# A change to a kernel

A Trainium2 kernel in raw Bass. Each change is traced through the code before it is run; then its result is given, and at the end why.

## The inputs

The reference program's inputs, by name, type and shape:

~~~text
x: float32 [3125, 128]
src: int32 [50000]
dst: int32 [50000]
edge_attr_128: float32 [50000, 128]
edge_type_8: int32 [50000]
L0_gnn_weight: float32 [8, 128, 128]
L0_gnn_self_loop_weight: float32 [128, 128]
L0_gnn_bias: float32 [128]
L1_gnn_W_l: float32 [128, 128]
L1_gnn_b_l: float32 [128]
L1_gnn_W_r: float32 [128, 128]
L1_gnn_gamma: float32 [128]
L1_gnn_beta: float32 [128]
L2_gnn_W1: float32 [256, 256]
L2_gnn_b1: float32 [256]
L2_gnn_W2: float32 [512, 128]
L2_gnn_b2: float32 [128]
L3_gnn_u: float32 [64, 128]
L3_gnn_W1a: float32 [256, 512]
L3_gnn_b1a: float32 [512]
L3_gnn_W2a: float32 [512, 128]
L3_gnn_b2a: float32 [128]
L3_gnn_W1u: float32 [384, 512]
L3_gnn_b1u: float32 [512]
L3_gnn_W2u: float32 [512, 128]
L3_gnn_b2u: float32 [128]
L3_gnn_gn_weight: float32 [128]
L3_gnn_gn_bias: float32 [128]
L3_gnn_gn_alpha: float32 [128]
~~~

## The kernel

This version passes the check below. Parts that the changes do not touch are left out, as marked.

~~~python
from contextlib import ExitStack
import concourse.bass as bass
from concourse import mybir
ALU = mybir.AluOpType
ACT = mybir.ActivationFunctionType
F32 = mybir.dt.float32
F16 = mybir.dt.float16
BF16 = mybir.dt.bfloat16
I32 = mybir.dt.int32
AX_X = mybir.AxisListType.X
P = 128
N = 3125
E = 50000
D = 128
R = 8
HID = 4 * D
TILES = (N + P - 1) // P
NP = TILES * P
TAIL = N - (TILES - 1) * P
BANK = 4
CHUNK = 125
U = 4
CHUNKS = E // CHUNK
GROUPS = CHUNKS // U
# ... lines 25 to 46 stand in the diff
    p_table = scratch("p_table", (N, HID))
# ... lines 48 to 54 stand in the diff
        def sem(name):
            return ctx.enter_context(nc.semaphore(name))
        arena = sb("arena", [P, TILES * TILES * P], F16)
# ... lines 58 to 71 stand in the diff
        at3 = [0]
        def late(n):
# ... lines 74 to 82 left out
        src_late = late(CHUNKS)[0:CHUNK, :].bitcast(I32)
        x3T = late(NP)
        hsum = late(TILES * HID).rearrange("p (t h) -> p t h", h=HID)
        rows_p = late(Q * U * HID).rearrange("p (s h) -> p s h", h=HID)
# ... lines 87 to 90 left out
        sT = rows_p.rearrange("p s h -> p (s h)")[:, 4096:4096 + NP]
        s_nodes = hidden.rearrange("p b u h -> p (b u h)")[:, 0:NP].rearrange("p (t d) -> p t d", d=D)
# ... lines 93 to 102 stand in the diff
        split = share[:, 0:TILES * 2 * D].rearrange("p (t s d) -> p t s d", t=TILES, s=2)
        square = share_f[:, 0:NP].rearrange("p (t d) -> p t d", d=D)
        xT_buf = share_f[:, 3200:3712]
        inv_b = share_f[:, 3712:4224]
        z_out = share_f[:, 4224:4736]
# ... lines 108 to 140 stand in the diff
        u_col = sb("u_col", [P, 1])
        b0_b, bl_b, gamma_b, beta_b, b2_b = (sb(n, [P, D]) for n in ("b0_b", "bl_b", "gamma_b", "beta_b", "b2_b"))
        mv = sb("mv", [P, TILES, 2])
        rstd = sb("rstd", [P, TILES])
        inv_deg = sb("inv_deg", [P, TILES])
# ... lines 146 to 163 stand in the diff
            scaled hst_mm hst_evac s_mm s_evac u_mm u_evac o_mm o_taken out_ready out_stored
# ... lines 165 to 177 stand in the diff
        p_stored = [sem(f"p_stored{i}") for i in range(2)]
        edge_loaded = [sem(f"edge_loaded{i}") for i in range(Q)]
        p_gathered = [sem(f"p_gathered{i}") for i in range(Q)]
        p_used = [sem(f"p_used{i}") for i in range(Q)]
        block = ctx.enter_context(nc.Block())
        def span_of(eng, group):
# ... lines 184 to 192 stand in the diff
        @block.sync
        def _(sp):
            def load(dst, src, done):
                sp.dma_start(dst, src).then_inc(done, 16)
            row = lambda name, n: a[name].rearrange("(a n) -> a n", a=1).broadcast_to([P, n])
            load(dst_g, a["dst"].rearrange("(g e) -> g e", e=GE), s["loaded_dst"])
            sp.wait_ge(s["zeroed"], 1)
            load(xT[:, 0:N], a["xT"], s["loaded_w"])
            load(w_rel, a["w_rel"], s["loaded_w"])
# ... lines 202 to 242 stand in the diff
                if full:
                    load(x_grp[g % 2][:, 0:full * D].rearrange("p (t d) -> p t d", d=D),
                         by_tile(a["x"][t0 * P:(t0 + full) * P, :]), x_loaded[g % 2])
                else:
# ... lines 247 to 252 stand in the diff
            load(by_tile(x1_table), val, x1_stored)
            def inv_groups(base):
                for g, (t0, k) in enumerate(NODE_GROUPS):
                    if base + g >= 1:
                        sp.wait_ge(s["dense_taken"], base + g)
# ... lines 258 to 308 left out
            sp.wait_ge(s["out_ready"], 1)
            load(by_tile(out[0:N - TAIL, :]), val3[:, 0:TILES - 1, :], s["out_stored"])
            load(out[N - TAIL:N, :], val3[0:TAIL, TILES - 1, :], s["out_stored"])
            sp.wait_ge(s["out_stored"], 32)
            sp.wait_ge(x2_stored, 16)
            sp.wait_ge(x1_stored, 16)
        @block.gpsimd
# ... lines 316 to 326 stand in the diff
            pool.iota(src_line, pattern=[[1, NP]], base=-MID, channel_multiplier=0,
                      allow_small_or_imprecise_dtypes=True).then_inc(s["consts"], 1)
            pool.memset(ones[:], 1.0).then_inc(s["consts"], 1)
            pool.memset(zero16[:], 0.0).then_inc(s["consts"], 1)
            pool.memset(span[:, 2 * GROUPS:], 0).then_inc(s["consts"], 1)
            pool.memset(dst_f[:, CHUNKS:], -1.0).then_inc(s["consts"], 1)
# ... lines 333 to 381 stand in the diff
            sqrt_of(rstd[:], 1)
            for g, (t0, k) in enumerate(NODE_GROUPS):
                act.wait_ge(s["turn_mm"], g + 1)
                if g >= 1:
                    act.wait_ge(s["lin_mm"], g)
                act.copy(xT_buf[:, 0:k * P], ps[2][:, 0:k * P]).then_inc(s["turn_evac"], 1)
# ... lines 388 to 393 stand in the diff
                    act.wait_ge(s["hid_mm"], 2 * g + h + 1)
                    if g >= 1:
# ... lines 396 to 427 left out
            with act.Fori(0, GROUPS // 2) as it:
                for half in range(2):
                    for u in range(U):
                        act.wait_ge(s["pre_done"], it * (2 * U) + (half * U + u + 1))
                        row = hidden[0:CHUNK, half, u, :]
# ... lines 433 to 450 left out
            sqrt_of(rstd[:], 7)
        @block.tensor
# ... lines 453 to 505 stand in the diff
                    with pe.Fori(first + 1, end):
                        n = pe.snap(more, min_val=1, max_val=2 * GROUPS * TILES + 1)
                        pe.wait_ge(s["more_ready"], n)
                        pe.wait_ge(s["more_added"], n)
                        for u in range(U):
# ... lines 511 to 526 stand in the diff
                    pe.wait_ge(s["x_used"], g - 1)
                for i in range(k):
                    ins = mm(ps[3 + g % 2][:, i * P:(i + 1) * P], xT_grp[g % 2][:, i * P:(i + 1) * P], w_self[:],
                             start=True, stop=True)
                ins.then_inc(s["x_mm"], 1)
            pe.wait_ge(s["inv_tr"], 1)
            pe.transpose(ps[7][0:TILES, 0:P], inv_deg[:], ident[:]).then_inc(s["inv_tr"], 1)
# ... lines 534 to 542 left out
            def turn_group(g, base):
                t0, k = NODE_GROUPS[g]
                if base + g >= 1:
                    pe.wait_ge(s["turn_evac"], base + g)
# ... lines 547 to 549 left out
            def column_sums(src, bank, n):
                pe.wait_ge(s["col_ready"], n)
                for t in range(TILES):
# ... lines 553 to 558 stand in the diff
                pe.wait_ge(s["turn_evac"], g + 1)
# ... lines 560 to 631 left out
            def edge_products(it, q, first=False):
                pe.wait_ge(edge_loaded[q], it * 16 + 16)
                for u in range(U):
                    if not first:
                        pe.wait_ge(s["pre_done"], it * (Q * U) + (q * U + u + 1 - U))
                    mm(ps[u][0:CHUNK, :], edge_in[:, q, u * CHUNK:(u + 1) * CHUNK], w1a[:, 1, :],
                       start=True, stop=True).then_inc(s["edge_ready"], 1)
# ... lines 639 to 646 stand in the diff
                ins.then_inc(s["seg_first"], 1)
# ... lines 648 to 702 left out
        def _(dve):
            chain = [0]
            def link(ins):
                chain[0] += 1
                ins.then_inc(s["dve_step"], 1)
                dve.wait_ge(s["dve_step"], chain[0])
            tt, ts, stt = dve.tensor_tensor, dve.tensor_scalar, dve.scalar_tensor_tensor
            def over_tiles(v, n=TILES):
# ... lines 711 to 794 stand in the diff
                        n = dve.snap(more, min_val=1, max_val=2 * GROUPS * TILES + 1)
# ... lines 796 to 813 stand in the diff
                link(ins)
# ... lines 815 to 817 left out
                ts(rstd[:], mv[:, :, 1], LN_EPS, None, ALU.add).then_inc(s["var_ready"], 1)
                dve.wait_ge(s["std_ready"], n_sqrt)
# ... lines 820 to 823 left out
                return ins
# ... lines 825 to 837 stand in the diff
            dve.wait_ge(s["inv_tr"], 2)
            dve.tensor_copy(aggT_buf[0:TILES, 256:256 + P], ps[7][0:TILES, 0:P]).then_inc(s["inv_row"], 1)
            layer_norm(1, val)
            normalise(val).then_inc(s["x1_ready"], 1)
            dve.wait_ge(s["x1_ready"], 1)
            split_rows()
            def dense_taken(g, base):
                t0, k = NODE_GROUPS[g]
                dve.wait_ge(s["dense_mm"], base + g + 1)
# ... lines 847 to 852 stand in the diff
                tt(val[:, t0:t0 + k, :], tiles_of(ps[3], k), over_tiles(bl_b[:], k), ALU.add).then_inc(s["lin_taken"], 1)
            dve.wait_ge(s["inv_stored"], 16)
# ... lines 855 to 950 left out
            def hidden_rows(it, q):
                dve.wait_ge(p_gathered[q], it * (16 * U) + 16 * U)
                for u in range(U):
                    dve.wait_ge(s["edge_ready"], it * (Q * U) + (q * U + u + 1))
                    tt(hidden[0:CHUNK, q % 2, u, :], ps[u][0:CHUNK, :], rows_p[0:CHUNK, q * U + u, :],
                       ALU.add).then_inc(s["pre_done"], 1)
            first, _ = span_of(dve, 0)
            one_hots(first, 0, 0, s["oh_first_ready"])
# ... lines 959 to 970 stand in the diff
            for t in range(TILES):
                dve.wait_ge(s["s_mm"], t + 1)
                stt(s_nodes[:, t, :], b2a_b, has_edge[:, t:t + 1], ps[2 + t % 2][:, 0:D],
                    ALU.mult, ALU.add).then_inc(s["s_evac"], 1)
            for g, (t0, k) in enumerate(NODE_GROUPS):
                dve.wait_ge(s["o_mm"], g + 1)
                tt(val3[:, t0:t0 + k, :], tiles_of(ps[6 + g % 2], k), over_tiles(b2u_b, k), ALU.add).then_inc(s["o_taken"], 1)
# ... lines 978 to 994 left out
EARLY_LOADS = 14
# ... lines 996 to 1025 left out
~~~

## The check

Each version is built for the chip and then run in the instruction-level simulator with its race detector on. The run must end, and the outputs must be finite and agree with the reference within bounds. A version can fail by a data race, a semaphore race, a deadlock, NaN or inf, wrong values, a read of memory that it has not written, or a refusal by the build. The simulator fills memory that was never written with NaN and refuses most reads of bytes that still belong to an earlier tile.

## Change 1, to the kernel above

~~~diff
--- before.py
+++ after.py
@@ -25,22 +25,18 @@
 GE = CHUNK * U
 Q = 4
 ROUNDS = GROUPS // Q
-SUB = 64
-SUBS = NP // SUB
-BLOCKS_A_BANK = 512 // SUB
-CP = 2
-STEPS = CHUNKS // CP
+A_BANKS = (TILES + BANK - 1) // BANK
 MID = NP // 2
 LN_EPS = 1e-5
 ROW_SCALE = 4096.0
-assert CHUNK * CHUNKS == E and ROUNDS * Q * U == CHUNKS and STEPS * CP == CHUNKS and SUBS * SUB == NP
+assert CHUNK * CHUNKS == E and ROUNDS * Q * U == CHUNKS
+assert TILES % BANK == 1 and U % 2 == 0
 assert MID <= 2048 and (D - 1) ** 0.5 * ROW_SCALE < 65504
 NODE_GROUPS = [(g * BANK, min(BANK, TILES - g * BANK)) for g in range((TILES + BANK - 1) // BANK)]
 NG = len(NODE_GROUPS)
 def build(nc, a, out):
     scratch = lambda name, shape, dt=F32: nc.dram_tensor(name, shape, dt, kind="Internal").ap()
-    rel_table = scratch("rel_table", (N * R, D))
-    messages = scratch("messages", (E, D))
+    rel_table = scratch("rel_table", (N * R, 3 * D), BF16)
     x1_table = scratch("x1_table", (NP, D))
     x2_table = scratch("x2_table", (NP, D))
     z_table = scratch("z_table", (NP, D))
@@ -48,7 +44,6 @@
     inv_table = scratch("inv_table", (NP,))
     tile_table = scratch("tile_table", (GROUPS, 2), I32)
     by_tile = lambda table: table.rearrange("(t p) d -> p t d", p=P)
-    messages_v = messages.rearrange("(c p) d -> p c d", p=CHUNK)
     with ExitStack() as ctx:
         def sb(name, shape, dt=F32):
             return ctx.enter_context(nc.sbuf_tensor(name, shape, dt))
@@ -58,14 +53,15 @@
         AT = arena[:, :].rearrange("p (t j n) -> p t j n", t=TILES, j=TILES)
         def in_arena(start_f32, n_f32):
             return arena[:, 2 * start_f32:2 * (start_f32 + n_f32)].bitcast(F32)
-        at = [(TILES - 5) * NP // 2]
+        at = [(TILES - 6) * NP // 2]
         def early(n):
             at[0] += n
             assert at[0] <= TILES * NP // 2
             return in_arena(at[0] - n, n)
         xT = early(NP)
         w_rel = early(R * D)
-        wide = early(2 * R * D).rearrange("p (b n) -> p b n", b=2)
+        rel_parts = early(3 * R * D).bitcast(BF16).rearrange("p (b r s d) -> p b r s d", b=2, r=R, s=3)
+        rel_rest = early(R * D).rearrange("p (h r d) -> p h r d", h=2, d=D)
         src_c = early(CHUNKS)[0:CHUNK, :].bitcast(I32)
         typ_c = early(CHUNKS)[0:CHUNK, :].bitcast(I32)
         dst_c = early(CHUNKS)[0:CHUNK, :].bitcast(I32)
@@ -93,10 +89,9 @@
         hsT = edge_in.rearrange("p q e -> p (q e)")[:, 0:2 * HID].rearrange("p (b h) -> p b h", b=2)
         val3 = hsum.rearrange("p t h -> p (t h)")[:, 0:NP].rearrange("p (t d) -> p t d", d=D)
         share = sb("share", [P, TILES * 3 * D], F16)
-        oh_src = share[0:CHUNK, 0:CP * NP].rearrange("p (u n) -> p u n", u=CP)
-        src_line = share[0:CHUNK, CP * NP:(CP + 1) * NP]
+        oh_src = share[0:CHUNK, 0:2 * NP].bitcast(BF16).rearrange("p (u n) -> p u n", u=2)
+        src_line = share[0:CHUNK, 2 * NP:3 * NP]
         share_f = share[:, :].bitcast(F32)
-        rows_in = share_f[0:CHUNK, 0:Q * U * (D + 4)].rearrange("p (s d) -> p s d", d=D + 4)
         onehot = share_f[0:CHUNK, 2112:2112 + 3 * U * P].rearrange("p (b u n) -> p b u n", b=3, u=U)
         x_grp = [share_f[:, 3648:4160], share_f[:, 0:512]]
         xT_grp = [share_f[:, 4160:4672], share_f[:, 512:1024]]
@@ -108,33 +103,35 @@
         split3 = share[:, :].bitcast(BF16).rearrange("p (t s d) -> p t s d", t=TILES, s=3)
         nodes = sb("nodes", [P, TILES * (D + 4)])
         agg = nodes[:, :].rearrange("p (t d) -> p t d", d=D + 4)
-        val = agg[:, :, 0:D]
-        rows_g = nodes[0:CHUNK, 0:Q * U * D].rearrange("p (s d) -> p s d", d=D)
-        rel_c = nodes[0:CHUNK, 2048:2048 + CHUNKS].bitcast(I32)
-        src_f = nodes[0:CHUNK, 2448:2448 + CHUNKS]
+        deg = agg[:, :, 3]
+        val = agg[:, :, 4:D + 4]
         hT_buf = sb("hT_buf", [P, 2, 512])
         aggT_buf = sb("aggT_buf", [P, 512])
         dst_g = hT_buf[0:GROUPS, 0, 0:GE].bitcast(I32)
         dst_gf = hT_buf[0:GROUPS, 1, 0:GE]
+        rows_g = hT_buf[0:CHUNK, :, :].rearrange("p a n -> p (a n)").bitcast(BF16)[:, 0:U * (3 * D + 2)] \
+            .rearrange("p (u d) -> p u d", u=U)
         col_a = hT_buf[:, 0, 0:D]
         col_b = hT_buf[:, 1, 0:D]
         z_in = hT_buf
         stats = aggT_buf[:, 0:TILES * 6].rearrange("p (t s) -> p t s", s=6)
         z_mid = aggT_buf
+        rel_c = aggT_buf[0:CHUNK, 0:CHUNKS].bitcast(I32)
         dst_f = sb("dst_f", [CHUNK, CHUNKS + U])
-        oh_dst = sb("oh_dst", [CHUNK, CP, SUB], F16)
-        zero16 = sb("zero16", [1, P], F16)
+        oh_dst = sb("oh_dst", [CHUNK, 2, P], BF16)
+        zero16 = sb("zero16", [1, P], BF16)
         idx = sb("idx", [CHUNK, Q, U], I32)
         span = sb("span", [1, 2 * (GROUPS + 1)], I32)
-        sub_span = sb("sub_span", [1, 2 * SUBS], I32)
+        tile_span = sb("tile_span", [1, 2 * TILES], I32)
         lane = sb("lane", [P, P])
-        tile_off = sb("tile_off", [P, SUBS])
+        tile_off = sb("tile_off", [P, TILES])
         ident = sb("ident", [P, P])
         ones = sb("ones", [P, P])
         w_self = sb("w_self", [P, D])
         w_l = sb("w_l", [P, D])
         w_r = sb("w_r", [P, D])
         w1 = sb("w1", [P, 2, 2 * D])
+        src_f = w1[0:CHUNK, :, :].rearrange("p k n -> p (k n)")[:, 0:CHUNKS]
         w2 = sb("w2", [P, 2, 2, D])
         b1_col = sb("b1_col", [P, 2])
         b1u_col = sb("b1u_col", [P, 4])
@@ -146,18 +143,17 @@
         has_edge = sb("has_edge", [P, TILES])
         small = sb("small", [P, TILES])
         u_bias = sb("u_bias", [P, 4])
-        lows = share_f[0:GROUPS, 1024:1028]
-        spans_f = share_f[0:GROUPS, 1032:1034]
+        lows = share_f[0:GROUPS, 1024:1026]
         spans_i = share_f[0:GROUPS, 1036:1038].bitcast(I32)
-        weight_c = share_f[0:GROUPS, 1040:1044]
-        reach = share_f[0:GROUPS, 0:4 * SUBS].rearrange("p (q n) -> p q n", q=2)
-        reach_col = share_f[0:2 * SUBS, 4 * SUBS:4 * SUBS + 1]
-        reach_line = share_f[0:1, 4 * SUBS + 4:6 * SUBS + 4]
+        weight_c = share_f[0:GROUPS, 1040:1042]
+        reach = share_f[0:GROUPS, 0:2 * TILES]
+        reach_col = share_f[0:2 * TILES, 4 * TILES:4 * TILES + 1]
+        reach_line = share_f[0:1, 4 * TILES + 4:6 * TILES + 4]
         ps = [ctx.enter_context(nc.psum_tensor(f"ps{i}", [P, 512], F32)) for i in range(8)]
-        names = """zeroed loaded_w loaded_dst loaded_idx loaded_late loaded_e consts const_step spans_made spans_out
-            spans_in tables_made reach_made reach_tr reach_max reach_row subs_made rel_mm rel_evac_a rel_evac_v
-            idx_copied wait_carried block_done seg_first oh_first_ready first_added more_ready seg_more more_added
-            agg_clear dve_step act_step x_mm x_used var_ready std_ready x1_ready x2_ready inv_tr inv_row inv_stored
+        names = """zeroed loaded_w loaded_dst loaded_idx loaded_late loaded_e loaded_first consts const_step spans_made spans_out
+            spans_in tables_made reach_made reach_tr reach_max reach_row tiles_made rel_mm hi_ready rest_ready mid_ready lo_ready
+            idx_copied idx3_copied wait_carried tile_done bank_taken seg_first oh_first_ready first_added more_ready seg_more more_added
+            a_done dve_step act_step x_mm x_used var_ready std_ready x1_ready x2_ready inv_tr inv_row inv_stored
             split_ready dense_mm dense_taken turn_mm turn_evac lin_mm lin_taken inv_used col_ready col_mm x1_back
             square_done hid_mm hid_evac yz_mm z_evac y_evac split3_ready sum_mm sum_taken x2_loaded max_ready
             lse_ready x3_ready arena_free pre_done relu_done edge_ready p_mm p_evac ub_mm ub_ready hsum_clear
@@ -165,13 +161,9 @@
             xT3_evac turn3_mm z_split x1_used""".split()
         s = {n: sem(n) for n in names}
         rel_stored = [sem(f"rel_stored{i}") for i in range(2)]
-        gathered = [sem(f"gathered{i}") for i in range(Q)]
-        message_out = [sem(f"message_out{i}") for i in range(Q)]
-        message_in = [sem(f"message_in{i}") for i in range(Q)]
-        rows_used = [sem(f"rows_used{i}") for i in range(Q)]
-        oh_ready = [sem(f"oh_ready{i}") for i in range(CP)]
-        oh_used = [sem(f"oh_used{i}") for i in range(CP)]
-        block_taken = [sem(f"block_taken{i}") for i in range(2)]
+        gathered = [sem(f"gathered{i}") for i in range(U)]
+        oh_ready = [sem(f"oh_ready{i}") for i in range(2)]
+        oh_used = [sem(f"oh_used{i}") for i in range(2)]
         x_loaded = [sem(f"x_loaded{i}") for i in range(2)]
         x1_stored, x2_stored, z_stored, inv_loaded = sem("x1_stored"), sem("x2_stored"), sem("z_stored"), sem("inv_loaded")
         z_loaded = [sem(f"z_loaded{i}") for i in range(2)]
@@ -184,9 +176,9 @@
             first = eng.value_load(span[0:1, bass.ds(group * 2, 1)], min_val=0, max_val=TILES - 1)
             end = eng.value_load(span[0:1, bass.ds(group * 2 + 1, 1)], min_val=0, max_val=TILES)
             return first, end
-        def steps_of(eng, blk):
-            first = eng.value_load(sub_span[0:1, bass.ds(blk, 1)], min_val=0, max_val=STEPS - 1)
-            end = eng.value_load(sub_span[0:1, bass.ds(blk + SUBS, 1)], min_val=1, max_val=STEPS)
+        def groups_of(eng, tile):
+            first = eng.value_load(tile_span[0:1, bass.ds(tile, 1)], min_val=0, max_val=GROUPS - 1)
+            end = eng.value_load(tile_span[0:1, bass.ds(tile + TILES, 1)], min_val=1, max_val=GROUPS)
             return first, end
         def tiles_of(bank, k):
             return bank[:, 0:k * P].rearrange("p (t d) -> p t d", d=D)
@@ -202,41 +194,27 @@
             load(src_c, a["src_c"], s["loaded_idx"])
             load(typ_c, a["typ_c"], s["loaded_idx"])
             load(dst_c, a["dst_c"], s["loaded_idx"])
-            early_loads = [(w_self[:], a["w_self"]), (w_l[:], a["w_lT"]), (w_r[:], a["w_rT"]),
+            sp.wait_ge(s["spans_made"], 1)
+            load(tile_table, spans_i, s["spans_out"])
+            sp.wait_ge(s["spans_out"], 16)
+            load(span[:, 0:2 * GROUPS], tile_table.rearrange("(a g) s -> a (g s)", a=1), s["spans_in"])
+            for t in range(TILES):
+                n = P if t < TILES - 1 else TAIL
+                sp.wait_ge(s["lo_ready"], 2 * t + 2)
+                load(rel_table.rearrange("(n r) d -> n (r d)", r=R)[t * P:t * P + n, :],
+                     rel_parts[0:n, t % 2, :, :, :].rearrange("p r s d -> p (r s d)"), rel_stored[t % 2])
+            sp.wait_ge(s["a_done"], 1)
+            early_loads = [(w_self[:], a["w_self"]), (b0_b[:], row("b0", D)), (w_l[:], a["w_lT"]), (w_r[:], a["w_rT"]),
                            (w1[:], a["w1"].rearrange("(k p) n -> p k n", p=P)),
                            (w2[:, :, 0, :], a["w2"][0:2 * D, :].rearrange("(h p) n -> p h n", p=P)),
                            (w2[:, :, 1, :], a["w2"][2 * D:4 * D, :].rearrange("(h p) n -> p h n", p=P)),
                            (b1_col[:], a["b1_col"]), (b1u_col[:], a["b1u_col"]), (u_col[:], a["u_col"]),
-                           (b0_b[:], row("b0", D)), (bl_b[:], row("bl", D)), (gamma_b[:], row("gamma", D)),
+                           (bl_b[:], row("bl", D)), (gamma_b[:], row("gamma", D)),
                            (beta_b[:], row("beta", D)), (b2_b[:], row("b2", D))]
             assert len(early_loads) == EARLY_LOADS
-            for dst, src in early_loads:
-                load(dst, src, s["loaded_e"])
-            sp.wait_ge(s["spans_made"], 1)
-            load(tile_table, spans_i, s["spans_out"])
-            sp.wait_ge(s["spans_out"], 16)
-            load(span[:, 0:2 * GROUPS], tile_table.rearrange("(a g) s -> a (g s)", a=1), s["spans_in"])
-            for t in range(TILES):
-                n = P if t < TILES - 1 else TAIL
-                sp.wait_ge(s["rel_evac_a"], t + 1)
-                sp.wait_ge(s["rel_evac_v"], t + 1)
-                load(rel_table.rearrange("(n r) d -> n (r d)", r=R)[t * P:t * P + n, :], wide[0:n, t % 2, :],
-                     rel_stored[t % 2])
-            with sp.Fori(0, ROUNDS) as it:
-                for q in range(Q):
-                    sp.wait_ge(gathered[q], it * (16 * U) + 16 * U)
-                    load(messages_v[:, bass.ds((it * Q + q) * U, U), :], rows_g[:, q * U:(q + 1) * U, :], message_out[q])
-            for q in range(Q):
-                sp.wait_ge(message_out[q], 16 * ROUNDS)
-            sp.wait_ge(s["agg_clear"], 1)
-            with sp.Fori(0, ROUNDS) as it:
-                for q in range(Q):
-                    sp.wait_ge(rows_used[q], it + 1)
-                    load(rows_in[:, q * U:(q + 1) * U, 0:D], messages_v[:, bass.ds((it * Q + q) * U, U), :], message_in[q])
-            for g, (t0, k) in enumerate(NODE_GROUPS):
-                if g == 1:
-                    for q in range(Q):
-                        sp.wait_ge(rows_used[q], ROUNDS + 1)
+            for dst, src in early_loads[:2]:
+                load(dst, src, s["loaded_first"])
+            for g, (t0, k) in enumerate(NODE_GROUPS):
                 if g >= 2:
                     sp.wait_ge(s["x_used"], g - 1)
                 full = k if t0 + k < TILES else k - 1
@@ -247,6 +225,9 @@
                     load(x_grp[g % 2][0:TAIL, 0:D], a["x"][t0 * P:N, :], x_loaded[g % 2])
                 cols = min(N, (t0 + k) * P) - t0 * P
                 load(xT_grp[g % 2][:, 0:cols], a["xT"][:, t0 * P:t0 * P + cols], x_loaded[g % 2])
+                if g == 1:
+                    for dst, src in early_loads[2:]:
+                        load(dst, src, s["loaded_e"])
             sp.wait_ge(s["inv_row"], 1)
             load(inv_table.rearrange("(t p) -> t p", p=P), aggT_buf[0:TILES, 256:256 + P], s["inv_stored"])
             sp.wait_ge(s["x1_ready"], 1)
@@ -316,11 +297,11 @@
         def _(pool):
             pool.memset(xT[:, N:NP], 0.0).then_inc(s["zeroed"], 1)
             pool.memset(ident[:], 0.0).then_inc(s["const_step"], 1)
-            pool.iota(tile_off[:], pattern=[[SUB, SUBS]], base=0, channel_multiplier=0,
+            pool.iota(tile_off[:], pattern=[[P, TILES]], base=0, channel_multiplier=0,
                       allow_small_or_imprecise_dtypes=True).then_inc(s["consts"], 1)
-            pool.iota(weight_c[:, 0:2], pattern=[[-1, 2]], base=STEPS, channel_multiplier=-2,
+            pool.iota(weight_c[:, 0:1], pattern=[[0, 1]], base=GROUPS, channel_multiplier=-1,
                       allow_small_or_imprecise_dtypes=True).then_inc(s["consts"], 1)
-            pool.iota(weight_c[:, 2:4], pattern=[[1, 2]], base=1, channel_multiplier=2,
+            pool.iota(weight_c[:, 1:2], pattern=[[0, 1]], base=1, channel_multiplier=1,
                       allow_small_or_imprecise_dtypes=True).then_inc(s["consts"], 1)
             pool.iota(lane[:], pattern=[[1, P]], base=0, channel_multiplier=0,
                       allow_small_or_imprecise_dtypes=True).then_inc(s["consts"], 1)
@@ -333,49 +314,76 @@
             pool.wait_ge(s["const_step"], 1)
             pool.affine_select(out=ident[:], in_=ident[:], compare_op=ALU.not_equal, fill=1.0,
                                base=0, pattern=[[-1, P]], channel_multiplier=1).then_inc(s["consts"], 1)
-            def gather_group(q, table, buf, index, it, copies, done):
-                pool.tensor_copy(idx[:, q, :], index[:, bass.ds((it * Q + q) * U, U)]).then_inc(s["idx_copied"], 1)
-                pool.wait_ge(s["idx_copied"], copies + (q + 1) + it * Q)
+            def gather_group(q, table, buf, index, it, done):
+                pool.tensor_copy(idx[:, q, :], index[:, bass.ds((it * Q + q) * U, U)]).then_inc(s["idx3_copied"], 1)
+                pool.wait_ge(s["idx3_copied"], (q + 1) + it * Q)
                 pool.sem_inc(s["wait_carried"], 1)
                 for u in range(U):
                     pool.indirect_dma_start(buf[0:CHUNK, q * U + u, :], None, table,
                                             bass.IndirectOffsetOnAxis(ap=idx[:, q, u:u + 1], axis=0)).then_inc(done[q], 16)
+            for n in range(2 * TILES):
+                pool.wait_ge(s["mid_ready"], n + 1)
+                part = rel_parts[:, (n // 2) % 2, (n % 2) * 4:(n % 2) * 4 + 4, :, :]
+                pool.tensor_tensor(part[:, :, 2, :], rel_rest[:, n % 2], part[:, :, 1, :], ALU.subtract).then_inc(s["lo_ready"], 1)
+            seen = pool.alloc_register("pool_seen")
+            pool.reg_mov(seen, 1)
             pool.wait_ge(s["tables_made"], 3)
+            pool.wait_ge(s["tiles_made"], 1)
+            pool.memset(rows_g[:, :, 1:2], 1.0).then_inc(s["const_step"], 1)
             pool.wait_ge(rel_stored[0], 16 * ((TILES + 1) // 2))
             pool.wait_ge(rel_stored[1], 16 * (TILES // 2))
-            for q in range(Q):
-                gather_group(q, rel_table, rows_g, rel_c, 0, 0, gathered)
-            with pool.Fori(1, ROUNDS) as it:
-                for q in range(Q):
-                    pool.wait_ge(message_out[q], it * 16)
-                    gather_group(q, rel_table, rows_g, rel_c, it, 0, gathered)
+            pool.sem_inc(s["wait_carried"], 1)
+            with pool.Fori(0, TILES) as t:
+                first, end = groups_of(pool, t)
+                with pool.Fori(first, end) as group:
+                    n = pool.snap(seen, min_val=1, max_val=2 * GROUPS * TILES + 1)
+                    for pair in range(2):
+                        pool.wait_ge(oh_used[1], n + pair)
+                        pool.tensor_copy(idx[:, 0, 2 * pair:2 * pair + 2],
+                                         rel_c[:, bass.ds(group * U + 2 * pair, 2)]).then_inc(s["idx_copied"], 1)
+                        pool.wait_ge(s["idx_copied"], n + pair)
+                        pool.sem_inc(s["wait_carried"], 1)
+                        for u in (2 * pair, 2 * pair + 1):
+                            pool.indirect_dma_start(rows_g[:, u, 2:2 + 3 * D], None, rel_table,
+                                                    bass.IndirectOffsetOnAxis(ap=idx[:, 0, u:u + 1], axis=0)).then_inc(gathered[u], 16)
+                    pool.reg_add(seen, seen, 2)
             pool.wait_ge(s["loaded_late"], 16 * LATE_LOADS)
             pool.wait_ge(p_stored[0], 16 * ((TILES + 1) // 2))
             pool.wait_ge(p_stored[1], 16 * (TILES // 2))
             for q in range(Q):
-                gather_group(q, p_table, rows_p, src_late, 0, GROUPS, p_gathered)
+                gather_group(q, p_table, rows_p, src_late, 0, p_gathered)
             with pool.Fori(1, ROUNDS) as it:
                 for q in range(Q):
                     pool.wait_ge(s["pre_done"], it * (Q * U) + ((q + 1) * U - Q * U))
-                    gather_group(q, p_table, rows_p, src_late, it, GROUPS, p_gathered)
+                    gather_group(q, p_table, rows_p, src_late, it, p_gathered)
         @block.scalar
         def _(act):
-            for t in range(TILES):
-                act.wait_ge(s["rel_mm"], t + 1)
+            def mid(n):
+                act.wait_ge(s["rest_ready"], n + 1)
+                part = rel_parts[:, (n // 2) % 2, (n % 2) * 4:(n % 2) * 4 + 4, :, :]
+                act.copy(part[:, :, 1, :], rel_rest[:, n % 2]).then_inc(s["mid_ready"], 1)
+            for n in range(2 * TILES):
+                t = n // 2
+                act.wait_ge(s["rel_mm"], n + 1)
                 if t >= 2:
                     act.wait_ge(rel_stored[t % 2], 16 * (t // 2))
-                act.copy(wide[:, t % 2, 0:512], ps[2 * (t % 2)][:, :]).then_inc(s["rel_evac_a"], 1)
+                part = rel_parts[:, t % 2, (n % 2) * 4:(n % 2) * 4 + 4, :, :]
+                act.copy(part[:, :, 0, :], ps[n % 4][:, :].rearrange("p (r d) -> p r d", d=D)).then_inc(s["hi_ready"], 1)
+                if n >= 1:
+                    mid(n - 1)
+            mid(2 * TILES - 1)
             act.wait_ge(rel_stored[0], 16 * ((TILES + 1) // 2))
             act.wait_ge(rel_stored[1], 16 * (TILES // 2))
             act.wait_ge(s["tables_made"], 3)
             with act.Fori(0, TILES) as t:
-                for par in range(2):
-                    act.wait_ge(s["block_done"], t * 2 + (par + 1))
-                    for b in range(4):
-                        j0, j1 = b * BLOCKS_A_BANK, min(TILES, (b + 1) * BLOCKS_A_BANK)
-                        ins = act.copy(AT[:, bass.ds(t, 1), j0:j1, par * SUB:(par + 1) * SUB].rearrange("p a j n -> p (a j) n"),
-                                       ps[4 * par + b][:, 0:(j1 - j0) * SUB].rearrange("p (j n) -> p j n", n=SUB))
-                    ins.then_inc(block_taken[par], 1)
+                act.wait_ge(s["tile_done"], t + 1)
+                for b in range(A_BANKS):
+                    j0, j1 = b * BANK, min(TILES, (b + 1) * BANK)
+                    ins = act.copy(AT[:, bass.ds(t, 1), j0:j1, :].rearrange("p a j n -> p (a j) n"),
+                                   tiles_of(ps[b], j1 - j0))
+                    if b == A_BANKS - 1:
+                        ins = act.copy(agg[:, bass.ds(t, 1), 3:D + 4].rearrange("p a d -> p (a d)"), ps[b][:, P:P + D + 1])
+                    ins.then_inc(s["bank_taken"], 1)
             def sqrt_of(arr, n):
                 act.wait_ge(s["var_ready"], n)
                 act.activation(arr, arr, ACT.Sqrt).then_inc(s["std_ready"], 1)
@@ -388,6 +396,7 @@
             sqrt_of(small[:], 2)
             sqrt_of(col_b, 3)
             sqrt_of(rstd[:], 4)
+            act.wait_ge(s["loaded_e"], 16 * (EARLY_LOADS - 2))
             def hidden_group(g):
                 t0, k = NODE_GROUPS[g]
                 for h in range(2):
@@ -453,53 +462,53 @@
         def _(pe):
             mm = pe.matmul
             pe.wait_ge(s["loaded_w"], 32)
-            for t in range(TILES):
-                for h, evac in enumerate((s["rel_evac_a"], s["rel_evac_v"])):
-                    if t >= 2:
-                        pe.wait_ge(evac, t - 1)
-                    ins = mm(ps[2 * (t % 2) + h][:, :], xT[:, t * P:(t + 1) * P], w_rel[:, h * 512:(h + 1) * 512],
-                             start=True, stop=True)
-                ins.then_inc(s["rel_mm"], 1)
+            for n in range(2 * TILES):
+                if n >= 4:
+                    pe.wait_ge(s["rest_ready"], n - 3)
+                t, h = n // 2, n % 2
+                mm(ps[n % 4][:, :], xT[:, t * P:(t + 1) * P], w_rel[:, h * 512:(h + 1) * 512],
+                   start=True, stop=True).then_inc(s["rel_mm"], 1)
             pe.wait_ge(s["consts"], 10)
             pe.wait_ge(s["reach_made"], 1)
-            pe.transpose(ps[4][0:2 * SUBS, 0:GROUPS], reach[:, 0, :], ident[0:GROUPS, 0:GROUPS]).then_inc(s["reach_tr"], 1)
+            pe.transpose(ps[4][0:2 * TILES, 0:GROUPS], reach, ident[0:GROUPS, 0:GROUPS]).then_inc(s["reach_tr"], 1)
             pe.wait_ge(s["reach_max"], 1)
-            pe.transpose(ps[5][0:1, 0:2 * SUBS], reach_col, ident[0:2 * SUBS, 0:2 * SUBS]).then_inc(s["reach_row"], 1)
-            steps = pe.alloc_register("pe_steps")
-            pe.reg_mov(steps, 1)
-            pe.wait_ge(s["subs_made"], 1)
-            pe.wait_ge(s["rel_evac_a"], TILES)
-            pe.wait_ge(s["rel_evac_v"], TILES)
+            pe.transpose(ps[5][0:1, 0:2 * TILES], reach_col, ident[0:2 * TILES, 0:2 * TILES]).then_inc(s["reach_row"], 1)
+            seen = pe.alloc_register("pe_seen")
+            pe.reg_mov(seen, 1)
+            def sum_chunks(t, opening):
+                n = pe.snap(seen, min_val=1, max_val=2 * GROUPS * TILES + 1)
+                for u in range(U):
+                    slot = u % 2
+                    opens = opening and u == 0
+                    pe.wait_ge(oh_ready[slot], n + u // 2)
+                    for j in range(TILES):
+                        if opens and j % BANK == 0:
+                            pe.wait_ge(s["bank_taken"], t * A_BANKS + (j // BANK + 1))
+                        c0 = (j % BANK) * P
+                        mm(ps[j // BANK][:, c0:c0 + P], oh_src[:, slot, j * P:(j + 1) * P], oh_dst[:, slot, :],
+                           start=opens and j % BANK == 0, stop=False, skip_group_check=True)
+                    pe.wait_ge(gathered[u], n * 8 + 8)
+                    bank = ps[A_BANKS - 1]
+                    mm(bank[:, P:P + D + 1], oh_dst[:, slot, :], rows_g[:, u, 1:D + 2], start=False, stop=False,
+                       skip_group_check=True)
+                    for part in (1, 2):
+                        ins = mm(bank[:, P + 1:P + D + 1], oh_dst[:, slot, :], rows_g[:, u, 2 + part * D:2 + (part + 1) * D],
+                                 start=False, stop=False, skip_group_check=True)
+                    ins.then_inc(oh_used[slot], 1)
+                pe.reg_add(seen, seen, 2)
+            pe.wait_ge(s["tiles_made"], 1)
+            pe.wait_ge(s["rest_ready"], 2 * TILES)
+            pe.wait_ge(s["const_step"], 2)
             with pe.Fori(0, TILES) as t:
-                for par in range(2):
-                    pe.wait_ge(block_taken[par], t + 1)
-                    first, end = steps_of(pe, t * 2 + par)
-                    for b in range(4):
-                        n = min(BLOCKS_A_BANK, TILES - b * BLOCKS_A_BANK) * SUB
-                        mm(ps[4 * par + b][:, 0:n], zero16[:], src_line[0:1, 0:n], start=True, stop=False,
-                           skip_group_check=True)
-                    with pe.Fori(first, end):
-                        n = pe.snap(steps, min_val=1, max_val=SUBS * STEPS + 1)
-                        for u in range(CP):
-                            pe.wait_ge(oh_ready[u], n)
-                            for j in range(TILES):
-                                c0 = (j % BLOCKS_A_BANK) * SUB
-                                ins = mm(ps[4 * par + j // BLOCKS_A_BANK][:, c0:c0 + SUB],
-                                         oh_src[:, u, j * P:(j + 1) * P], oh_dst[:, u, :], start=False, stop=False,
-                                         skip_group_check=True)
-                            ins.then_inc(oh_used[u], 1)
-                        pe.reg_add(steps, steps, 1)
-                    mm(ps[4 * par + 3][:, 0:SUB], zero16[:], src_line[0:1, 0:SUB], start=False, stop=True,
-                       skip_group_check=True).then_inc(s["block_done"], 1)
+                first, end = groups_of(pe, t)
+                sum_chunks(t, True)
+                with pe.If(end > first + 1):
+                    with pe.Fori(first + 1, end):
+                        sum_chunks(t, False)
+                mm(ps[A_BANKS - 1][:, 0:P], zero16[:], zero16[:], start=False, stop=True,
+                   skip_group_check=True).then_inc(s["tile_done"], 1)
             more = pe.alloc_register("pe_more")
             pe.reg_mov(more, 1)
-            def add_group(k, width, rhs_of, slot, banks):
-                pe.wait_ge(s["oh_first_ready"], k + 1)
-                pe.wait_ge(s["first_added"], k + 1)
-                for u in range(U):
-                    ins = mm(ps[banks[slot]][:, 0:width], onehot[:, slot, u, :], rhs_of(u), start=(u == 0), stop=(u == U - 1))
-                ins.then_inc(s["seg_first"], 1)
-                return None
             def add_more(group, width, rhs_of, bank):
                 first, end = span_of(pe, group)
                 with pe.If(end > first + 1):
@@ -511,16 +520,9 @@
                             ins = mm(ps[bank][:, 0:width], onehot[:, 2, u, :], rhs_of(u), start=(u == 0), stop=(u == U - 1))
                         ins.then_inc(s["seg_more"], 1)
                         pe.reg_add(more, more, 1)
-            for par in range(2):
-                pe.wait_ge(block_taken[par], TILES + 1)
+            pe.wait_ge(s["bank_taken"], A_BANKS * (TILES + 1))
             pe.wait_ge(s["spans_in"], 16)
-            with pe.Fori(0, ROUNDS) as it:
-                for q in range(Q):
-                    pe.wait_ge(message_in[q], it * 16 + 16)
-                    rhs_of = lambda u: rows_in[:, q * U + u, 0:D + 1]
-                    add_group(it * Q + q, D + 1, rhs_of, q % 2, (0, 1))
-                    add_more(it * Q + q, D + 1, rhs_of, 2)
-            pe.wait_ge(s["loaded_e"], 16 * EARLY_LOADS)
+            pe.wait_ge(s["loaded_first"], 32)
             for g, (t0, k) in enumerate(NODE_GROUPS):
                 pe.wait_ge(x_loaded[g % 2], 32 * (g // 2 + 1))
                 if g >= 2:
@@ -553,6 +555,7 @@
                     k = P if t < TILES - 1 else TAIL
                     ins = mm(ps[bank][:, 0:D], ones[0:k, :], src[0:k, t, :], start=(t == 0), stop=(t == TILES - 1))
                 ins.then_inc(s["col_mm"], 1)
+            pe.wait_ge(s["loaded_e"], 16 * (EARLY_LOADS - 2))
             def lin_group(g):
                 t0, k = NODE_GROUPS[g]
                 pe.wait_ge(s["dense_taken"], g + 1)
@@ -639,8 +642,8 @@
             def hidden_rows(it, q, last=False):
                 pe.wait_ge(s["relu_done"], it * (Q * U) + (q + 1) * U)
                 k = it * Q + q
-                pe.wait_ge(s["oh_first_ready"], k + (GROUPS + 1) + 1)
-                pe.wait_ge(s["first_added"], k + (GROUPS + 1))
+                pe.wait_ge(s["oh_first_ready"], k + 1)
+                pe.wait_ge(s["first_added"], k + 1)
                 for u in range(U):
                     ins = mm(ps[4 + q % 2][:, :], onehot[:, q % 2, u, :], hidden[0:CHUNK, q % 2, u, :],
                              start=(u == 0), stop=(u == U - 1))
@@ -711,84 +714,79 @@
                 return v.rearrange("p (a d) -> p a d", a=1).broadcast_to([P, n, D])
             dve.sem_inc(s["first_added"], 2)
             dve.sem_inc(s["more_added"], 1)
-            for x in (*rows_used, *oh_used, *block_taken):
-                dve.sem_inc(x, 1)
+            for x in oh_used:
+                dve.sem_inc(x, 2)
+            dve.sem_inc(s["bank_taken"], A_BANKS)
             dve.wait_ge(s["loaded_dst"], 16)
             link(dve.tensor_copy(dst_gf, dst_g))
-            halves = dst_gf.rearrange("g (q e) -> g q e", q=2)
-            dve.tensor_reduce(lows[:, 0:2], halves, AX_X, ALU.min)
-            link(dve.tensor_reduce(lows[:, 2:4], halves, AX_X, ALU.max))
-            tt(spans_f[:, 0:1], lows[:, 0:1], lows[:, 1:2], ALU.min)
-            link(tt(spans_f[:, 1:2], lows[:, 2:3], lows[:, 3:4], ALU.max))
-            link(dve.tensor_copy(spans_i, spans_f))
+            dve.tensor_reduce(lows[:, 0:1], dst_gf, AX_X, ALU.min)
+            link(dve.tensor_reduce(lows[:, 1:2], dst_gf, AX_X, ALU.max))
+            link(dve.tensor_copy(spans_i, lows))
             link(ts(spans_i, spans_i, P.bit_length() - 1, None, ALU.arith_shift_right))
             ts(spans_i[:, 1:2], spans_i[:, 1:2], 1, None, ALU.add).then_inc(s["spans_made"], 1)
             dve.wait_ge(s["consts"], 10)
-            for q in range(2):
-                ts(reach[:, q, 0:SUBS], tile_off[0:GROUPS, :], lows[:, 2 + q:3 + q], weight_c[:, q:q + 1], ALU.is_le, ALU.mult)
-                link(ts(reach[:, q, SUBS:], tile_off[0:GROUPS, :], float(SUB), lows[:, q:q + 1], ALU.add, ALU.is_gt))
-                link(ts(reach[:, q, SUBS:], reach[:, q, SUBS:], weight_c[:, 2 + q:3 + q], None, ALU.mult))
-            tt(reach[:, 0, :], reach[:, 0, :], reach[:, 1, :], ALU.max).then_inc(s["reach_made"], 1)
+            ts(reach[:, 0:TILES], tile_off[0:GROUPS, :], lows[:, 1:2], weight_c[:, 0:1], ALU.is_le, ALU.mult)
+            link(ts(reach[:, TILES:], tile_off[0:GROUPS, :], float(P), lows[:, 0:1], ALU.add, ALU.is_gt))
+            ts(reach[:, TILES:], reach[:, TILES:], weight_c[:, 1:2], None, ALU.mult).then_inc(s["reach_made"], 1)
             dve.wait_ge(s["loaded_idx"], 48)
             stt(rel_c, src_c, float(R), typ_c, ALU.mult, ALU.add).then_inc(s["tables_made"], 1)
             ts(src_f, src_c, float(MID), None, ALU.subtract).then_inc(s["tables_made"], 1)
             dve.tensor_copy(dst_f[:, 0:CHUNKS], dst_c).then_inc(s["tables_made"], 1)
-            for t in range(TILES):
-                dve.wait_ge(s["rel_mm"], t + 1)
-                if t >= 2:
-                    dve.wait_ge(rel_stored[t % 2], 16 * (t // 2))
-                dve.tensor_copy(wide[:, t % 2, 512:1024], ps[2 * (t % 2) + 1][:, :]).then_inc(s["rel_evac_v"], 1)
+            for n in range(2 * TILES):
+                dve.wait_ge(s["hi_ready"], n + 1)
+                if n >= 2:
+                    dve.wait_ge(s["lo_ready"], n - 1)
+                part = rel_parts[:, (n // 2) % 2, (n % 2) * 4:(n % 2) * 4 + 4, :, :]
+                tt(rel_rest[:, n % 2], ps[n % 4][:, :].rearrange("p (r d) -> p r d", d=D), part[:, :, 0, :],
+                   ALU.subtract).then_inc(s["rest_ready"], 1)
             dve.wait_ge(s["reach_tr"], 1)
-            dve.tensor_reduce(reach_col, ps[4][0:2 * SUBS, 0:GROUPS], AX_X, ALU.max).then_inc(s["reach_max"], 1)
+            dve.tensor_reduce(reach_col, ps[4][0:2 * TILES, 0:GROUPS], AX_X, ALU.max).then_inc(s["reach_max"], 1)
             dve.wait_ge(s["reach_row"], 1)
             row = reach_line
-            link(ts(row[:, 0:SUBS], ps[5][0:1, 0:SUBS], -1.0, float(STEPS), ALU.mult, ALU.add))
-            link(ts(row[:, 0:SUBS], row[:, 0:SUBS], float(STEPS - 1), None, ALU.min))
-            link(stt(row[:, SUBS:], row[:, 0:SUBS], 1.0, ps[5][0:1, SUBS:2 * SUBS], ALU.add, ALU.max))
-            dve.tensor_copy(sub_span[:], row).then_inc(s["subs_made"], 1)
-            dve.wait_ge(s["subs_made"], 1)
+            link(ts(row[:, 0:TILES], ps[5][0:1, 0:TILES], -1.0, float(GROUPS), ALU.mult, ALU.add))
+            link(ts(row[:, 0:TILES], row[:, 0:TILES], float(GROUPS - 1), None, ALU.min))
+            link(stt(row[:, TILES:], row[:, 0:TILES], 1.0, ps[5][0:1, TILES:2 * TILES], ALU.add, ALU.max))
+            dve.tensor_copy(tile_span[:], row).then_inc(s["tiles_made"], 1)
+            dve.wait_ge(s["tiles_made"], 1)
             dve.wait_ge(s["tables_made"], 3)
             dve.wait_ge(s["spans_out"], 16)
-            steps = dve.alloc_register("dve_steps")
-            dve.reg_mov(steps, 1)
-            with dve.Fori(0, SUBS) as blk:
-                first, end = steps_of(dve, blk)
-                with dve.Fori(first, end) as step:
-                    n = dve.snap(steps, min_val=1, max_val=SUBS * STEPS + 1)
-                    for u in range(CP):
-                        dve.wait_ge(oh_used[u], n)
-                        chunk = bass.ds(step * CP + u, 1)
-                        ts(oh_src[:, u, :], src_line, src_f[:, chunk], None, ALU.is_equal)
-                        ts(oh_dst[:, u, :], lane[0:CHUNK, 0:SUB], tile_off[0:CHUNK, bass.ds(blk, 1)], dst_f[:, chunk],
-                           ALU.add, ALU.is_equal).then_inc(oh_ready[u], 1)
-                    dve.reg_add(steps, steps, 1)
-            total = dve.snap(steps, min_val=1, max_val=SUBS * STEPS + 1)
-            for u in range(CP):
-                dve.wait_ge(oh_used[u], total)
-            for q in range(Q):
-                dve.wait_ge(message_out[q], 16 * ROUNDS)
-            link(dve.memset(rows_in[:, :, D:D + 1], 1.0))
-            link(dve.memset(agg, 0.0))
-            dve.sem_inc(s["agg_clear"], 1)
+            seen = dve.alloc_register("dve_seen")
+            dve.reg_mov(seen, 1)
+            with dve.Fori(0, TILES) as t:
+                first, end = groups_of(dve, t)
+                with dve.Fori(first, end) as group:
+                    n = dve.snap(seen, min_val=1, max_val=2 * GROUPS * TILES + 1)
+                    for u in range(U):
+                        slot = u % 2
+                        dve.wait_ge(oh_used[slot], n + (u // 2 + 1))
+                        chunk = bass.ds(group * U + u, 1)
+                        ts(oh_src[:, slot, :], src_line, src_f[:, chunk], None, ALU.is_equal)
+                        ts(oh_dst[:, slot, :], lane[0:CHUNK, :], tile_off[0:CHUNK, bass.ds(t, 1)], dst_f[:, chunk],
+                           ALU.add, ALU.is_equal).then_inc(oh_ready[slot], 1)
+                    dve.reg_add(seen, seen, 2)
+            total = dve.snap(seen, min_val=1, max_val=2 * GROUPS * TILES + 1)
+            for slot in range(2):
+                dve.wait_ge(oh_used[slot], total + 1)
+            dve.sem_inc(s["a_done"], 1)
+            dve.wait_ge(s["bank_taken"], A_BANKS * (TILES + 1))
             more = dve.alloc_register("dve_more")
             dve.reg_mov(more, 1)
             dve.wait_ge(s["spans_in"], 16)
             def one_hots(tile, group, slot, ready):
-                for u in range(U):
-                    ins = ts(onehot[:, slot, u, :], lane[0:CHUNK, :], tile_off[0:CHUNK, bass.ds(tile * (P // SUB), 1)],
-                             dst_f[:, bass.ds(group * U + u, 1)], ALU.add, ALU.is_equal)
-                ins.then_inc(ready, 1)
+                lanes = lane[0:CHUNK, :].rearrange("p (a n) -> p a n", a=1).broadcast_to([CHUNK, U, P])
+                dsts = dst_f[:, bass.ds(group * U, U)].rearrange("p (u a) -> p u a", a=1).broadcast_to([CHUNK, U, P])
+                stt(onehot[:, slot], lanes, tile_off[0:CHUNK, bass.ds(tile, 1)], dsts, ALU.add, ALU.is_equal).then_inc(ready, 1)
             def add_part(total, tile, bank, width, done):
                 part = total[:, bass.ds(tile, 1), 0:width].rearrange("p a d -> p (a d)")
                 tt(part, ps[bank][:, 0:width], part, ALU.add).then_inc(done, 1)
-            def take_group(group, slot, total, width, banks, more_bank, before, ahead=None):
+            def take_group(group, slot, total, width, banks, more_bank, ahead=None):
                 nxt, _ = span_of(dve, group + 1)
                 one_hots(nxt, group + 1, 1 - slot, s["oh_first_ready"])
                 if ahead:
                     ahead()
                 first, end = span_of(dve, group)
-                dve.wait_ge(s["seg_first"], group + (before + 1))
-                dve.wait_ge(s["first_added"], group + (before + 2))
+                dve.wait_ge(s["seg_first"], group + 1)
+                dve.wait_ge(s["first_added"], group + 2)
                 add_part(total, first, banks[slot], width, s["first_added"])
                 with dve.If(end > first + 1):
                     with dve.Fori(first + 1, end) as t:
@@ -796,18 +794,11 @@
                         one_hots(t, group, 2, s["more_ready"])
                         dve.wait_ge(s["seg_more"], n)
                         dve.wait_ge(s["more_added"], n)
-                        dve.wait_ge(s["first_added"], group + (before + 3))
+                        dve.wait_ge(s["first_added"], group + 3)
                         add_part(total, t, more_bank, width, s["more_added"])
                         dve.reg_add(more, more, 1)
                     dve.wait_ge(s["more_added"], dve.snap(more, min_val=1, max_val=2 * GROUPS * TILES + 1))
                     dve.sem_inc(s["wait_carried"], 1)
-            first, _ = span_of(dve, 0)
-            one_hots(first, 0, 0, s["oh_first_ready"])
-            with dve.Fori(0, ROUNDS) as it:
-                for q in range(Q):
-                    take_group(it * Q + q, q % 2, agg, D + 1, (0, 1), 2, 0)
-                    dve.sem_inc(rows_used[q], 1)
-            dve.wait_ge(s["first_added"], GROUPS + 2)
             def layer_norm(n_sqrt, v):
                 for t in range(TILES):
                     ins = dve.bn_stats(stats[:, t, :], v[:, t, :])
@@ -825,13 +816,15 @@
             def split_rows():
                 link(ts(split[:, :, 0, :], val, ROW_SCALE, None, ALU.mult))
                 stt(split[:, :, 1, :], val, ROW_SCALE, split[:, :, 0, :], ALU.mult, ALU.subtract).then_inc(s["split_ready"], 1)
-            ts(has_edge[:], agg[:, :, D], 0.0, None, ALU.is_gt)
-            link(ts(inv_deg[:], agg[:, :, D], 1.0, None, ALU.max))
+            ts(has_edge[:], deg, 0.0, None, ALU.is_gt)
+            link(ts(inv_deg[:], deg, 1.0, None, ALU.max))
             dve.reciprocal(inv_deg[:], inv_deg[:]).then_inc(s["inv_tr"], 1)
             for g, (t0, k) in enumerate(NODE_GROUPS):
                 dve.wait_ge(s["x_mm"], g + 1)
                 part = val[:, t0:t0 + k, :]
                 link(tt(part, tiles_of(ps[3 + g % 2], k), part, ALU.add))
+                if g == 0:
+                    dve.wait_ge(s["loaded_first"], 32)
                 link(tt(part, part, over_tiles(b0_b[:], k), ALU.add))
                 link(stt(part, part, 0.0, x_grp[g % 2][:, 0:k * D].rearrange("p (t d) -> p t d", d=D), ALU.max, ALU.add))
                 dve.sem_inc(s["x_used"], 1)
@@ -847,6 +840,7 @@
                 dve.wait_ge(inv_loaded, 16 * (base + g + 1))
                 stt(aggT_buf[:, 0:k * P], ps[g % 2][:, 0:k * P], 1.0 / ROW_SCALE, inv_b[:, 0:k * P],
                     ALU.mult, ALU.mult).then_inc(s["dense_taken"], 1)
+            dve.wait_ge(s["loaded_e"], 16 * (EARLY_LOADS - 2))
             def lin_taken(g):
                 t0, k = NODE_GROUPS[g]
                 dve.wait_ge(s["lin_mm"], g + 1)
@@ -959,12 +953,12 @@
             hidden_rows(0, 0)
             with dve.Fori(0, ROUNDS - 1) as it:
                 for q in range(Q):
-                    take_group(it * Q + q, q % 2, hsum, HID, (4, 5), 6, GROUPS,
+                    take_group(it * Q + q, q % 2, hsum, HID, (4, 5), 6,
                                lambda: hidden_rows(it + (q + 1) // Q, (q + 1) % Q))
             for q in range(Q):
-                take_group((ROUNDS - 1) * Q + q, q % 2, hsum, HID, (4, 5), 6, GROUPS,
+                take_group((ROUNDS - 1) * Q + q, q % 2, hsum, HID, (4, 5), 6,
                            (lambda: hidden_rows(ROUNDS - 1, q + 1)) if q + 1 < Q else None)
-            dve.wait_ge(s["first_added"], 2 * GROUPS + 2)
+            dve.wait_ge(s["first_added"], GROUPS + 2)
             for t in range(TILES):
                 ins = ts(hsum[:, t, :], hsum[:, t, :], inv_deg[:, t:t + 1], None, ALU.mult)
             ins.then_inc(s["scaled"], 1)
~~~

### Trace

1. Diff in order.
- Constants: SUB, SUBS, BLOCKS_A_BANK, CP and STEPS go; A_BANKS = 7 arrives (TILES 25, BANK 4, 25 % 4 = 1).
- DRAM: `rel_table` becomes bf16 [25000, 384]; `messages` is gone.
- Arena: `rel_parts`, `rel_rest` replace `wide`; the start moves to (TILES-6).
- `share`: `oh_src` is bf16, `rows_in` gone, span scratch reshaped.
- `nodes`: `deg` is column 3, `val` columns 4:132. `rows_g` moves to `hT_buf`, `rel_c` to `aggT_buf`, `src_f` to `w1`.
- `oh_dst` [125,2,128] and `zero16` are bf16; `tile_span`, `tile_off` count 25 tiles.
- Semaphores: `hi_ready`, `rest_ready`, `mid_ready`, `lo_ready`, `idx3_copied`, `bank_taken`, `a_done`, `loaded_first`, four `gathered`.
- SP: table stores wait `lo_ready`; early loads split 2 + 12, after `a_done`.
- Pool: `lo` part, register-driven gathers. ACT: hi, mid, tile evacuation. PE: `sum_chunks`. DVE: rest, spans, one-hots, single `stt` in `one_hots`, shifted counts.

2. Arena space. Start 19*3200/2 = 30400 f32 of 40000. Claims: 3200 + 1024 + 3072 + 1024 + 1200 = 9520, under 9600. `rel_parts` is 6144 bf16 = 2*8*3*128. `rel_rest` is 2*4*128 = 1024. Both views fit.

3. Table pipeline. PE writes `ps[n % 4]`; from n=4 it waits `rest_ready` n-3, so half n-4 is read by DVE, itself after ACT's `hi_ready`. ACT runs hi 0, hi 1, mid 0, hi 2, mid 1. DVE at n=2 waits `lo_ready` 1, which needs mid 0, issued right after hi 1. No cycle follows. Last trip: n=49, then `mid(49)`; pool reaches `lo_ready` 50; SP at t=24 waits 50.

4. Does hi overwrite a slot still being stored? At t=2 ACT waits `rel_stored[0]` 16, at t=4 32. Mid and lo of that slot follow hi through the semaphore chain. `rel_rest[n%2]` is freed by `lo_ready` n-1, and lo comes after mid's read. Closed.

5. Spans. `weight_c` gives 100-g and g+1; `lows` is [100,2]. For tile t, first = the lowest g whose maximum is at least 128t, clamped to 99; end = max(first+1, highest g+1 whose minimum is under 128t+128). The range is never empty, so each loop has a first trip. `reach` is [100,50], its transpose [50,100] in `ps[4]`, the second [1,50] in `ps[5]`. The rel products use only banks 0-3. Ten `consts` increments remain.

6. `share` scratch under `oh_src` (f32 0:3200). `reach` and `reach_line` are consumed before `tiles_made`; `spans_i` is read by the DMA that `spans_out` 16 closes before DVE's loop. `src_line` sits at 3200:4800 and is not touched by `oh_src`.

7. One-hot counts. `oh_used` starts at 2. DVE, n=1: u=0 waits 2, u=2 waits 3, reached when PE finished u=0. Next group n=3: waits 4 and 5, with 2+2 = 4 at its opening. PE waits `oh_ready` 1, 2, then 3, 4. After G groups total = 2G+1 and the last wait 2G+2 matches. Each `oh_used` rides the last message product, after every read of that slot's `oh_src` and `oh_dst`.

8. Gather reuse. Pool, n=1: waits 1 and 2, free at once. n=3: pair 0 waits `oh_used[1]` 3, meaning u=1 is finished, and u=0 too, since the Trainium skill's TensorE page has matmuls start and complete in program order. Pair 1 waits 4, meaning u=3. `gathered[u]` gets 16 per group; PE waits 16, then 3*8+8 = 32. One transfer per semaphore is in flight, because a new one needs PE past the old. The same chain protects `idx`; `idx_copied` waits 1, 2, 3, 4 match two copies per group.

9. Who wrote `rows_g`? A row is 386 bf16; four need 1544 of 2048. PE reads column 1 and 2:386. Column 1 comes from pool's memset; PE waits `const_step` 2. Column 0 is never read. The memset overlays `dst_g` and `dst_gf`, whose readers precede `tiles_made`, which pool awaits. Table row order is (s d): hi, mid, lo, matching the offsets 2, 130, 258.

10. PSUM. j=0,4,...,24 carry start on the first chunk. Bank 6 gets start on columns 0:128, and messages land at 128:257 of the same bank. Is stale data added there? The Trainium skill's PSUM page says a first matmul clears the bits of the whole 2 KiB bank over the quadrants written; all four quadrants are written, so the message product overwrites and mid and lo then add. No later start occurs in that tile. The missing stop on banks 0-5 has no hardware effect by that page, and the group check is skipped.

11. Evacuation. `bank_taken` starts at 7. t=0 waits 1..7; t=1 waits 8..14. ACT adds one per bank after `tile_done`, bank 6 only on its second copy. PE on bank b therefore never meets ACT on b. After 25 tiles the count is 182 = 7*26, the value PE and DVE await.

12. `agg[t, 3:132]` has 129 columns, equal to the 129 read. Columns 0:3 stay unwritten; `deg` and `val` avoid them. Empty destination lanes get zeros from the products, so no memset is needed. Later `val` writes leave column 3 alone.

13. AT writes for t >= 19 cover xT, parts and index inputs. ACT first waits both `rel_stored` totals and `tables_made` 3; PE's reads of xT precede `tile_done`. `rel_c` lies outside, in `aggT_buf`.

14. Removed SP waits: `rel_evac_a`, `rel_evac_v`, `gathered`, `message_out`, `agg_clear`, `rows_used`. x_grp[0] covers `src_line`, x_grp[1] covers `oh_src`; `a_done` follows both final `oh_used`, hence all reads by PE and DVE. `w1` over `src_f` is loaded after it too.

15. Early loads count 14. `loaded_first` 32 guards w_self (PE) and b0_b (DVE); `loaded_e` 192 guards the other twelve. Could `normalise(val)` want gamma before DVE's wait? Its body is left out; no printed line shows such a read.

16. Late phase. `first_added` 2: PE waits k+1, DVE k+2, ending at 102. `oh_first_ready` k+1 matches the lone opening `one_hots`. The new `stt` has shapes [125,4,128] throughout, an fp32 [125,1] scalar and both inputs at partition 0. Group 100 reads dst_f 400:404, filled with -1.

17. `idx3_copied` restarts its own count: q+1, then +4 a round. The idx slot 0 gathers are finished by the chain through `a_done` and the late loads.

18. Forecast: no fault met on printed lines. The riskiest access is the message sum sharing bank 6, closed by the start at j=24 and its `bank_taken` wait. Remaining doubt lies in the omitted `normalise` body and builder acceptance of the dynamic broadcast view.

Verdict before the run: it passes the check (chance of passing: 85 in 100).

### Result

The version passed the check.

## Why change 1 passed

A near version failed with a semaphore race:

~~~text
SemaphoreRace: PE (I-1844) waits for semaphore $105 loaded_e >= 32, which can be met by SP (I-114) (incremented it to 16), SP (I-115) (incremented it to 32) and also by SP (I-122) (incremented it to 80), SP (I-123) (incremented it to 96): on hardware the wait may pass after either.
~~~

From that version to this one:

~~~diff
--- before.py
+++ after.py
@@ -151,5 +151,5 @@
         reach_line = share_f[0:1, 4 * TILES + 4:6 * TILES + 4]
         ps = [ctx.enter_context(nc.psum_tensor(f"ps{i}", [P, 512], F32)) for i in range(8)]
-        names = """zeroed loaded_w loaded_dst loaded_idx loaded_late loaded_e consts const_step spans_made spans_out
+        names = """zeroed loaded_w loaded_dst loaded_idx loaded_late loaded_e loaded_first consts const_step spans_made spans_out
             spans_in tables_made reach_made reach_tr reach_max reach_row tiles_made rel_mm hi_ready rest_ready mid_ready lo_ready
             idx_copied idx3_copied wait_carried tile_done bank_taken seg_first oh_first_ready first_added more_ready seg_more more_added
@@ -214,5 +214,5 @@
             assert len(early_loads) == EARLY_LOADS
             for dst, src in early_loads[:2]:
-                load(dst, src, s["loaded_e"])
+                load(dst, src, s["loaded_first"])
             for g, (t0, k) in enumerate(NODE_GROUPS):
                 if g >= 2:
@@ -397,5 +397,5 @@
             sqrt_of(col_b, 3)
             sqrt_of(rstd[:], 4)
-            act.wait_ge(s["loaded_e"], 16 * EARLY_LOADS)
+            act.wait_ge(s["loaded_e"], 16 * (EARLY_LOADS - 2))
             def hidden_group(g):
                 t0, k = NODE_GROUPS[g]
@@ -523,5 +523,5 @@
             pe.wait_ge(s["bank_taken"], A_BANKS * (TILES + 1))
             pe.wait_ge(s["spans_in"], 16)
-            pe.wait_ge(s["loaded_e"], 32)
+            pe.wait_ge(s["loaded_first"], 32)
             for g, (t0, k) in enumerate(NODE_GROUPS):
                 pe.wait_ge(x_loaded[g % 2], 32 * (g // 2 + 1))
@@ -556,5 +556,5 @@
                     ins = mm(ps[bank][:, 0:D], ones[0:k, :], src[0:k, t, :], start=(t == 0), stop=(t == TILES - 1))
                 ins.then_inc(s["col_mm"], 1)
-            pe.wait_ge(s["loaded_e"], 16 * EARLY_LOADS)
+            pe.wait_ge(s["loaded_e"], 16 * (EARLY_LOADS - 2))
             def lin_group(g):
                 t0, k = NODE_GROUPS[g]
@@ -825,5 +825,5 @@
                 link(tt(part, tiles_of(ps[3 + g % 2], k), part, ALU.add))
                 if g == 0:
-                    dve.wait_ge(s["loaded_e"], 32)
+                    dve.wait_ge(s["loaded_first"], 32)
                 link(tt(part, part, over_tiles(b0_b[:], k), ALU.add))
                 link(stt(part, part, 0.0, x_grp[g % 2][:, 0:k * D].rearrange("p (t d) -> p t d", d=D), ALU.max, ALU.add))
@@ -841,5 +841,5 @@
                 stt(aggT_buf[:, 0:k * P], ps[g % 2][:, 0:k * P], 1.0 / ROW_SCALE, inv_b[:, 0:k * P],
                     ALU.mult, ALU.mult).then_inc(s["dense_taken"], 1)
-            dve.wait_ge(s["loaded_e"], 16 * EARLY_LOADS)
+            dve.wait_ge(s["loaded_e"], 16 * (EARLY_LOADS - 2))
             def lin_taken(g):
                 t0, k = NODE_GROUPS[g]
~~~

The easiest place to break was the split of the early loads. SP issues `early_loads[:2]`, then the x loads of groups 0 and 1, then `early_loads[2:]`. Its first `x_used` wait comes only at `if g >= 2`, so nothing makes the twelve later loads wait for a reader of the first two.

In the near version both batches incremented `loaded_e`, and PE waited for 32. The message says that SP (I-114) and (I-115) bring it to 16 and 32, but that SP (I-122) and (I-123), at 80 and 96, could also meet the wait. The DMA page gives the mechanism: each engine posts its +1 separately and completion is not FIFO. Parts of later loads can therefore fill the count while `w_self` is still landing. DVE's wait for 32 ahead of `b0_b` had the same form, though the message names only PE.

Here `load(dst, src, s["loaded_first"])` gives the two loads their own semaphore. Its 32 is all it ever receives. `loaded_e` gets 12 * 16 = 192, and each wait on it asks for `16 * (EARLY_LOADS - 2)` = 192, the full total. The rule comes from the message and agrees with the DMA page: a wait for part of a count is unsafe when later loads on that semaphore may already be in flight and are not ordered after the loads that the wait counts.

On a chip. No chip run of this version is shown, and a pass in the simulator leaves that open.

The trace in hindsight. The forecast was right. Step 15 decided it: it counts 2 + 12 loads and names `loaded_first` 32 and `loaded_e` 192. It does not ask whether other loads could fill the 32, so the real risk is closed by count only. Step 18 ranks bank 6 as riskiest; that step's start and `bank_taken` argument holds.

Recounted: 9520 of 9600 arena words, `oh_used` 2G+2, `gathered` 16 then 32, `bank_taken` 7 * 26 = 182, 1544 of 2048, 14 loads, `first_added` 102.

Step 15's doubt about `normalise` and step 18's about the broadcast view rested on left-out lines or the builder. The pass settles both for the check. Step 17's late-load chain also leans on left-out lines.

To carry over. When a batch of DMA loads is split so that a reader waits for the first part only, check whether later loads on the same semaphore can be in flight at that wait without being ordered after the loads that it counts. If they can, the partial count proves nothing, while a separate semaphore waited to its full total does.
